# A change to a kernel

A Trainium2 kernel in raw Bass. Each change is traced through the code before it is run; then its result is given, and at the end why.

## The inputs

From the reference program:

~~~python
kernel_name = 'mk_gnn_preln_d1_gnn_r8_42dbf4'
_drawn_inputs = setup_inputs
def setup_inputs(seed: int=0):
    np.random.seed(seed)
    _w = jnp.asarray
    def _rec_inputs():
        import jax
        import jax.numpy as jnp
        _gk = jax.random.key(seed)
        x = -0.0003713 + 1 * jax.random.normal(jax.random.fold_in(_gk, 1), (12500, 128), jnp.float32)
        src = jax.random.randint(jax.random.fold_in(_gk, 2), (200000,), 0, 12500, jnp.int32)
        dst = jax.random.randint(jax.random.fold_in(_gk, 3), (200000,), 0, 12500, jnp.int32)
        _o = jnp.argsort(dst, stable=True)
        src = src[_o]
        dst = dst[_o]
        edge_weight = jax.random.uniform(jax.random.fold_in(_gk, 12), (200000,), jnp.float32, 0.0, 0.999999)
        return (x, src, dst, edge_weight)
    x, src, dst, edge_weight = _rec_inputs()
    def _L0_gnn_setup():
        import jax
        import jax.numpy as jnp
        import numpy as np
        N = 12500
        D = 128
        M = 200000
        TOPK = 16
        DECAY_LAMBDA = 1.0
        key = jax.random.key(seed)
        ks = jax.random.split(key, 7)
        scale = 1.0 / np.sqrt(D)
        return {'node_feats': jax.random.normal(ks[0], (N, D), jnp.float32), 'edge_index': jax.random.randint(ks[1], (2, M), 0, N, dtype=jnp.int64), 'edge_dt': jax.random.uniform(ks[2], (M,), jnp.float32), 'W_self': jax.random.normal(ks[3], (D, D), jnp.float32) * scale, 'W_msg': jax.random.normal(ks[4], (D, D), jnp.float32) * scale, 'W_Q': jax.random.normal(ks[5], (D, D), jnp.float32) * scale, 'W_K': jax.random.normal(ks[6], (D, D), jnp.float32) * scale}
    _L0_gnn_all = _L0_gnn_setup()
    _L0_gnn_in = {k: v for k, v in _L0_gnn_all.items() if k in ('W_self', 'W_msg', 'W_Q', 'W_K')}
    del _L0_gnn_all
    return {'x': x, 'src': src, 'dst': dst, 'edge_weight': edge_weight, 'L0_gnn_W_self': _L0_gnn_in['W_self'], 'L0_gnn_W_msg': _L0_gnn_in['W_msg'], 'L0_gnn_W_Q': _L0_gnn_in['W_Q'], 'L0_gnn_W_K': _L0_gnn_in['W_K']}
def setup_inputs(seed=0):
    import zlib
    import numpy as np
    out = dict(_drawn_inputs(seed))
    spreads = {}
    factors = {}
    for name, (base, spread) in spreads.items():
        noise = np.random.default_rng([zlib.crc32(name.encode()), seed]).standard_normal(out[name].shape)
        drawn = base * np.exp(spread * noise) if base else spread * noise
        out[name] = jnp.asarray(drawn.astype(out[name].dtype))
    for name, factor in factors.items():
        out[name] = (out[name] * factor).astype(out[name].dtype)
    return out
~~~

## The kernel

This version passes the check below. Parts that the changes do not touch are left out, as marked.

~~~python
import itertools
import concourse.bass as bass
from concourse import mybir
from contextlib import ExitStack
class Line:
    def __init__(self, sem, names):
        self.sem, self.names = sem, names
        self.done = 0
    def mark(self, ins, b, name):
        at = b * len(self.names) + self.names.index(name)
        assert at == self.done, (b, name, self.done)
        self.done += 1
        ins.then_inc(self.sem, 1)
    def at(self, b, name):
        return b * len(self.names) + self.names.index(name) + 1
    def wait(self, eng, b, name):
        if b >= 0:
            eng.wait_ge(self.sem, self.at(b, name))
def gnn_kernel(nc, x, src, dst, ew, w_self, w_msg, w_q, w_k, out):
    f32, i32, bf16, i16 = mybir.dt.float32, mybir.dt.int32, mybir.dt.bfloat16, mybir.dt.int16
    ALU, ACT, AX = mybir.AluOpType, mybir.ActivationFunctionType, mybir.AxisListType
    N, D, M = 12500, 128, 200000
    NB, B = 125, 100
    T, TP, SLOT = 18, 18, 48
    DW = 3 * SLOT + 2
    CAP = T * 128
    RUN = 1600
    NR = M // RUN
    CUT = 400
    MP = M + CAP
    ROWS = 98
    SCALE = 1.0 / D ** 0.5
    NEG = -3.0e38
    TAKEN = -3.4e38
    LEAST = -2.0e38
    TINY = 1.0e-30
    EPS = 1e-5
    GG = [4, 4, 4, 2, 4]
    GQ = [4, 4, 4, 4, 2]
    OC = [0, 6, 12, 18]
    RED = [8, 10]
    GP = [5, 5, 4, 4]
    SURE = 16
    AHEAD = 8
    CH = [16, 16, 16, 16, 16, 18]
    NCH = len(CH)
    C0 = [sum(CH[:c]) for c in range(NCH + 1)]
    RAW = 4
    NE = 7
    NI = 6
    LEAD_AT = 79
    LEAD_LESS = 34
    NM = 3
    PIECE = 4
    LEAD = 5
    CP = [1, 1, 1, 1, 1, 5]
    H = nc.dram_tensor("H_table", [N, D], f32, kind="Internal").ap()
    D16 = nc.dram_tensor("D16_table", [1, MP], i16, kind="Internal").ap()
    META = nc.dram_tensor("META_table", [4, MP], f32, kind="Internal").ap()
    ctx = ExitStack()
    with ctx:
        def sb(name, shape, dt=f32):
            return ctx.enter_context(nc.sbuf_tensor(name, shape, dt))
        def pb(name):
            return ctx.enter_context(nc.psum_tensor(name, [128, 512], f32))
        def sem(name):
            return ctx.enter_context(nc.semaphore(name))
# ... lines 68 to 76 left out
        A = sb("A", [128, 128])
        WsT = sb("WsT", [128, 128])
# ... lines 79 to 81 left out
        X = sb("X", [128, ROWS, 128])
# ... lines 83 to 95 left out
        Z = sb("Z", [128, 2 * T * 128])
# ... lines 97 to 115 left out
        MR = [sb(f"MR{q}", [128, 128]) for q in range(NM)]
        dec_ = [sb(f"dec{q}", [128, TP]) for q in range(NI)]
# ... lines 118 to 121 left out
        hT = [sb(f"hT{q}", [128, 128]) for q in range(5)]
        G3 = [sb(f"G3{q}", [128, 3, 128], bf16) for q in range(2)]
        Gr = sb("Gr", [128, 128])
        Et = [sb(f"E{q}", [128, T * 128]) for q in range(2)] + [Z[:, 0:T * 128], Z[:, T * 128:2 * T * 128]] + [
            X[:, a:a + T, :].rearrange("p t d -> p (t d)") for a in (26 - T, 26, 26 + T)]
        P = X[:, 26 + 2 * T:26 + 3 * T, :].rearrange("p t d -> p (t d)")
        junk = X[:, 26 + 3 * T:26 + 4 * T, :].rearrange("p t d -> p (t d)")
        OT = [sb(f"OT{q}", [128, T, 128], bf16) for q in range(3)]
        O = [sb(f"O{q}", [128, T * 128], bf16) for q in range(3)]
        D01 = [sb(f"D01{q}", [128, T, SLOT], bf16) for q in range(NI)]
        Dm = sb("Dm", [128, T, DW], bf16)
        DmW = Dm[:, :, :].rearrange("p t c -> p (t c)").bitcast(f32).rearrange("p (t c) -> p t c", t=T)
        srct = Z[0:NR, RUN:2 * RUN]
        dect = sb("dect", [NR, RUN])
        XL = X[0:NR, 73:98, :].rearrange("p r d -> p (r d)")
# ... lines 137 to 142 left out
        sd = [sb(f"sd{q}", [128, TP]) for q in range(2)]
        s2 = sb("s2", [128, TP, 2], bf16)
        s2w = s2[:, :, :].rearrange("p t k -> p (t k)").bitcast(f32)
        sr = sb("sr", [128, TP])
# ... lines 147 to 150 left out
        DEG = sb("DEG", [128, B])
        CNT = sb("CNT", [128, B])
# ... lines 153 to 162 left out
        V = sb("V", [128, 2])
# ... lines 164 to 167 left out
        Us = sb("Us", [128, 128])
        Os = sb("Os", [128, 128])
        ob = [sb(f"ob{q}", [128, 128]) for q in range(2)]
        def weighted(b):
            return P if b < B - 1 else junk
        hot = X[:, 16, 0:B]
# ... lines 174 to 177 left out
        FM = sb("FM", [128, 4])
# ... lines 179 to 182 left out
        FE, FOT, FO, GF, DG, FW, FP, UA, EQ, KP, CU = (X[:, k, :] for k in range(11))
        C1, C2 = X[:, 12:14, :].rearrange("p a b -> p (a b)"), X[:, 14:16, :].rearrange("p a b -> p (a b)")
        FC = 16 + 128
        pAW = pb("pAW")
        pA, pW = pAW[:, 0:128], pAW[:, 128:128 + 6 * T].rearrange("p (t i v) -> p t i v", i=3, v=2)
        pBC = pb("pBC")
        pB, pC = pBC[:, 0:128], pBC[:, 128:256]
        pG = [pb(f"pG{g}") for g in range(3)]
        pS = pb("pS")
        pHM, pL = pS[:, 160:160 + TP], pS[:, 192:192 + TP]
        pU = pb("pU")
        pO = pU[:, 128:256]
        pM = pU[:, 256:384]
        pT = pb("pT")
        def gx(g):
            return pG[g][:, :] if g < 3 else pS[:, 256:512] if g == 3 else pT[:, :]
        s_x = [sem(f"s_x{c}") for c in range(NCH)]
        s_w = sem("s_w")
        s_dst = sem("s_dst")
        s_src = sem("s_src")
        s_ew = sem("s_ew")
        s_io = sem("s_io")
        s_v = sem("s_v")
        s_a = sem("s_a")
# ... lines 207 to 219 left out
        s_er = sem("s_er")
        s_gp = [sem(f"s_gp{k}") for k in range(AHEAD)]
        s_relay = sem("s_relay")
        s_fl = sem("s_fl")
        s_fg = sem("s_fg")
        s_tick = sem("s_tick")
        SEL = ["deg", "pen", "Shm", "Sl", "Sm", "m8a", "top", "mr1", "m8b", "thr", "cnt", "Vh", "Vr", "Vm", "Vl"]
        VM = Line(sem("VM"), [f"s{g}" for g in range(5)] + ["r0", "r1", "sd", "sh", "sr", "sm", "sl", "sw", "D"])
        VW = Line(sem("VW"), SEL + ["we", "dx", "ge", "w", "rec"])
        VF = Line(sem("VF"), ["mix", "fin"])
        VA = Line(sem("VA"), ["idx", "dec", "D01"])
        VB = Line(sem("VB"), ["Gr", "Gl"])
        VO = Line(sem("VO"), ["O0", "O1", "O2"])
        PG = Line(sem("PG"), ["Gx0", "Gx1", "Gx2", "Gx3"])
        PX = Line(sem("PX"), ["Gx4"])
        PT = Line(sem("PT"), [f"T{g}" for g in range(5)])
        PM = Line(sem("PM"), ["self", "agg0", "agg1", "agg2", "agg3", "out"])
        PS_ = Line(sem("PSc"), ["Sc"])
        PW = Line(sem("PW"), ["Wx"])
        PA = Line(sem("PA"), ["mT"])
        PB = Line(sem("PB"), ["hT", "G"])
        LP = Line(sem("LP"), ["P2", "P3"])
        AC = Line(sem("AC"), ["cp"])
        AX_ = Line(sem("AX"), ["den"])
        AE = Line(sem("AE"), ["ed"])
        AT = Line(sem("AT"), [f"T{g}" for g in range(5)])
        AU = Line(sem("AU"), ["self", "U"])
        AM = Line(sem("AM"), ["P0", "P1", "P2", "P3"])
        AB = Line(sem("AB"), ["hT", "Gh", "Gm"])
# ... lines 249 to 251 left out
        def landed(eng, b, t):
            if b >= 0:
                k = t % AHEAD
                eng.wait_ge(s_gp[k], 16 * ((1 if k < 2 else 2) * b + t // AHEAD + (0 if k == 1 else 1)))
        class Once:
            def __init__(self, sm, names):
                self.sem, self.names, self.done = sm, names, 0
            def mark(self, ins, name):
                assert self.names[self.done] == name, (name, self.names[self.done])
                self.done += 1
                ins.then_inc(self.sem, 1)
            def wait(self, eng, name):
                eng.wait_ge(self.sem, self.names.index(name) + 1)
# ... lines 265 to 274 left out
        VS = Once(s_v, vn)
# ... lines 276 to 278 left out
        AS = Once(s_a, an + ["A", "WsT", "WmT", f"h{NCH - 1}", "zero2"] + [f"{k}{b}" for b in range(RAW) for k in ("rsqrt", "raw")])
        PS = Once(s_p, ["src0", "smp", "last", "rb", "A", "WsT", "WmT"])
        IO = Once(s_io, ["iota", "pidx", "boff", "boffp", "thr", "eid", "cmask"])
# ... lines 282 to 291 left out
        RUNS = [(0, 112), (112, NR)]
        R_ = slice(0, NB)
        def step(engine, fn, dmas=0):
            return ("step", engine, fn, dmas)
        def repeat(kind, steps):
            return (kind, None, steps, 0)
        def fetch(e, v):
            for k in (0, 1, 3):
                last = e.dma_start(FM[:, k:k + 1], META[k, bass.ds(v["e0"], 128)].rearrange("(p a) -> p a", a=1),
                                   allow_slow_non_contiguous=True).then_inc(s_fl, 16)
            return last
        SCORES = [
            step("SP", fetch, 3),
            step("DVE", lambda e, v: (e.tensor_copy(fidx[:, :], FM[:, 0:1]),
                                      e.tensor_tensor(fdl[:, :], FM[:, 1:2], bcol[:, :], ALU.subtract))[-1]),
# ... lines 307 to 309 left out
            step("DVE", lambda e, v: e.tensor_scalar(FOT, iota[:, :], fdl[:, 0:1], None, ALU.is_equal)),
# ... lines 311 to 313 left out
            step("DVE", lambda e, v: e.tensor_tensor_reduce(out=DG, in0=FE, in1=pB[:, 0:128], scale=1.0, scalar=0.0,
                                                            op0=ALU.mult, op1=ALU.add, accum_out=fs[:, 0:1])),
            step("DVE", lambda e, v: e.tensor_tensor(fs[:, 1:2], fs[:, 0:1], FM[:, 3:4], ALU.mult)),
            step("DVE", lambda e, v: e.tensor_scalar(DG, ident[:, :], fs[:, 1:2], None, ALU.mult)),
            step("PE", lambda e, v: e.matmul(pS[R_, 0:128], lhsT=FOT[:, R_], rhs=DG, start=True, stop=True)),
            step("DVE", lambda e, v: e.tensor_scalar(EQ[R_, :], FO[R_, :], 1.0, -NEG, ALU.subtract, ALU.mult)),
            step("DVE", lambda e, v: e.tensor_tensor(C1[R_, 16:FC], pS[R_, 0:128], EQ[R_, :], ALU.add)),
        ]
        BEST = [
# ... lines 323 to 325 left out
            step("DVE", lambda e, v: e.tensor_copy(C1[R_, 0:16], v8[R_, 0:16])),
        ]
        MIX = [
            step("DVE", lambda e, v: (e.scalar_tensor_tensor(EQ[R_, :], C1[R_, 16:FC], v8[R_, 15:16], FO[R_, :], ALU.is_equal, ALU.mult),
                                      e.tensor_scalar(KP[R_, :], C1[R_, 16:FC], v8[R_, 15:16], None, ALU.is_gt))[-1]),
            step("DVE", lambda e, v: e.tensor_tensor_scan(CU[R_, :], EQ[R_, :], EQ[R_, :], tie[R_, 0:1], ALU.add, ALU.max)),
            step("DVE", lambda e, v: e.tensor_copy(tie[R_, 0:1], CU[R_, 127:128])),
            step("DVE", lambda e, v: e.scalar_tensor_tensor(EQ[R_, :], CU[R_, :], tie[R_, 1:2], EQ[R_, :], ALU.is_le, ALU.mult)),
            step("DVE", lambda e, v: e.tensor_tensor(KP[R_, :], KP[R_, :], EQ[R_, :], ALU.add)),
            step("ACT", lambda e, v: e.activation(FW[R_, :], C1[R_, 16:FC], ACT.Exp, bias=neg[R_, :])),
            step("DVE", lambda e, v: e.scalar_tensor_tensor(FW[R_, :], FW[R_, :], rden[R_, 0:1], KP[R_, :], ALU.mult, ALU.mult)),
# ... lines 337 to 339 left out
            step("DVE", lambda e, v: e.tensor_tensor(UA[:, R_], UA[:, R_], pU[:, R_], ALU.add)),
        ]
        HEAVY = [
# ... lines 343 to 351 left out
            step("DVE", lambda e, v: e.tensor_scalar(neg[R_, :], v8[R_, 0:1], -1.0, None, ALU.mult)),
            step("ACT", lambda e, v: e.activation(ex[R_, 0:16], v8[R_, 0:16], ACT.Exp, bias=neg[R_, :])),
            step("DVE", lambda e, v: e.tensor_scalar(wk[R_, 0:16], v8[R_, 0:16], v8[R_, 15:16], None, ALU.is_equal)),
            step("DVE", lambda e, v: e.tensor_reduce(tie[R_, 1:2], wk[R_, 0:16], AX.X, ALU.add)),
            step("DVE", lambda e, v: e.tensor_reduce(den[R_, :], ex[R_, 0:16], AX.X, ALU.add)),
# ... lines 357 to 360 left out
            step("DVE", lambda e, v: e.scalar_tensor_tensor(ob[0][R_, :], pO[R_, :], 0.0, xb[0][R_, :], ALU.max, ALU.add)),
            step("SP", lambda e, v: e.dma_start(out[bass.ds(v["b"] * NB, NB), :], ob[0][R_, :]).then_inc(s_fl, 16), 1),
        ]
        FLAGS = [
            step("DVE", lambda e, v: e.tensor_scalar(hot[R_, :], CNT[R_, :], float(SURE), None, ALU.is_gt)),
            step("DVE", lambda e, v: e.scalar_tensor_tensor(hot[R_, :], DEG[R_, :], float(SLOT), hot[R_, :], ALU.is_gt, ALU.max)),
            step("PE", lambda e, v: e.matmul(pS[0:1, 0:B], lhsT=ones[R_, :], rhs=hot[R_, :], start=True, stop=True)),
            step("DVE", lambda e, v: (e.tensor_scalar(hrow[:, 0:B], pS[0:1, 0:B], 0.0, None, ALU.is_gt),
                                      e.tensor_tensor(hrow[:, B:2 * B], rbf[0:1, 1:B + 1], alf[0:1, 0:B], ALU.subtract),
                                      e.tensor_tensor(hrow[:, 2 * B:3 * B], alf[0:1, 1:B + 1], alf[0:1, 0:B], ALU.subtract))[-1]),
            step("DVE", lambda e, v: (e.tensor_scalar(hgap[:, 1:B + 1], hrow[:, 2 * B:3 * B], float((T - 1) * 128), None, ALU.is_gt),
                                      e.tensor_scalar(hnone[:, 1:B + 1], hrow[:, 2 * B:3 * B], 0.0, None, ALU.is_equal),
                                      e.memset(hgap[:, 0:1], 0.0), e.memset(hnone[:, 0:1], 0.0))[-1]),
            step("DVE", lambda e, v: e.tensor_tensor_scan(hlost[:, 0:B], hnone[:, 0:B], hgap[:, 0:B], 0.0, ALU.mult, ALU.max)),
            step("DVE", lambda e, v: e.scalar_tensor_tensor(hrow[:, 2 * B:3 * B], hrow[:, B:2 * B], float(CAP),
                                                            hrow[:, 0:B], ALU.is_gt, ALU.max)),
            step("DVE", lambda e, v: e.tensor_tensor(hrow[:, 2 * B:3 * B], hrow[:, 2 * B:3 * B], hlost[:, 0:B], ALU.max)),
            step("DVE", lambda e, v: e.tensor_reduce(hrow[:, 3 * B:3 * B + 1], hrow[:, 2 * B:3 * B], AX.X, ALU.add)),
            step("DVE", lambda e, v: (e.tensor_copy(hint[:, 0:B], hrow[:, 2 * B:3 * B]),
                                      e.tensor_copy(hint[:, B:B + 1], hrow[:, 3 * B:3 * B + 1]))[-1]),
        ]
        CLOSE = [step("SP", None)]
        def relay(eng, me):
# ... lines 384 to 386 left out
            v = {}
            def held(sm, value):
                eng.wait_ge(sm, value)
                eng.sem_inc(s_tick, 1)
            def walk(steps):
# ... lines 392 to 437 left out
        def _(eng):
            eng.dma_start(ms[:, :], src[0:T * 128].rearrange("(t e) -> t e", e=128)).then_inc(s_ms, 16)
            for p, q in RUNS:
                eng.dma_start(rawi[p:q, 1:], dst2[p:q, :]).then_inc(s_dst, 16)
            eng.dma_start(rawi[1:NR, 0:1], dst2[0:NR - 1, RUN - 1:RUN], allow_slow_non_contiguous=True).then_inc(s_dst, 16)
            def pieces(c):
                return [(0, 112, r, min(r + PIECE, C0[c + 1])) for r in range(C0[c], C0[c + 1], PIECE)] + [(112, 127, C0[c], C0[c + 1])]
            def load_rows(c):
                a, z = C0[c], C0[c + 1]
                for p, q, u, v in pieces(c):
                    eng.dma_start(X[p:q, u:v, :], xr[p:q, u:v, :]).then_inc(s_x[c], 16)
                eng.dma_start(X[127:128, a:z, :], x[tail + a:tail + z, :].rearrange("(p r) d -> p r d", p=1)).then_inc(s_x[c], 16)
# ... lines 450 to 454 left out
            def meta(b):
                q = b % NM
                PA.wait(eng, b - NM, "mT")
                r = eng.value_load(alrow[0:1, b:b + 1], min_val=0, max_val=M)
                for k in (0, 2, 3):
                    eng.dma_start(MR[q][32 * k:32 * k + T, :],
                                  META[k, bass.ds(r, CAP)].rearrange("(t e) -> t e", e=128)).then_inc(s_mr[q], 16)
            def spread(b):
                q = b % 2
                VO.wait(eng, b - 2, "O2")
                r = eng.value_load(alrow[0:1, b:b + 1], min_val=0, max_val=M)
                eng.dma_start(dB[q][:, :], D16[0:1, bass.ds(r, CAP)].to_broadcast([128, CAP])).then_inc(s_db[q], 16)
            def load_h(b):
                q = b % 2
                PB.wait(eng, b - 2, "hT")
                eng.dma_start(hb[q][0:NB, :], H[b * NB:(b + 1) * NB, :]).then_inc(s_hb[q], 16)
            def load_x(b):
                q = b % 2
                VF.wait(eng, b - 2, "fin")
                eng.dma_start(xb[q][0:NB, :], x[b * NB:(b + 1) * NB, :]).then_inc(s_xb[q], 16)
            def store(b):
                VF.wait(eng, b, "fin")
                eng.dma_start(out[b * NB:(b + 1) * NB, :], ob[b % 2][0:NB, :]).then_inc(s_st[b % 2], 16)
            VS.wait(eng, "cp")
# ... lines 479 to 528 left out
            def stored():
                eng.wait_ge(s_late, 32)
                eng.wait_ge(s_st[0], 16 * (B // 2))
                eng.wait_ge(s_st[1], 16 * (B // 2))
# ... lines 533 to 535 left out
        def _(eng):
# ... lines 537 to 545 left out
            def gather(b, t, signal):
                q = b % NE
                return eng.indirect_dma_start(
                    out=Et[q][:, t * 128:(t + 1) * 128], out_offset=None, in_=x if b < RAW else H,
                    in_offset=bass.IndirectOffsetOnAxis(ap=idx[b % NI][:, t:t + 1], axis=0)).then_inc(signal, 16)
            total = eng.alloc_register("total")
            eng.reg_mov(total, 0)
            def edges_of(b):
                r0 = eng.value_load(alrow[0:1, b:b + 1], min_val=0, max_val=M)
                r1 = eng.value_load(alrow[0:1, b + 1:b + 2], min_val=0, max_val=M)
                return eng.snap(r1 - r0, min_val=0, max_val=M)
            def in_step(b, t):
# ... lines 558 to 561 left out
                elif 1 < u < 6:
                    PM.wait(eng, a - 3, f"agg{u - 2}")
                elif u == 6:
                    AU.wait(eng, a - 3, "U")
                elif u == 7:
                    PT.wait(eng, a, "T0")
# ... lines 568 to 577 left out
                elif u == 13:
                    VM.wait(eng, a - 1, "D")
                elif u == 14:
                    PG.wait(eng, a, "Gx3")
                elif u == 15:
                    VF.wait(eng, a - 3, "fin")
            n = None
            for b in range(B):
                VA.wait(eng, b, "idx")
                in_step(b, 1)
                PM.wait(eng, b - NE, "agg3")
                if b == 2:
                    AS.wait(eng, "zero1")
                if b == RAW:
                    eng.wait_ge(s_ht, 16 * nht)
                    AS.wait(eng, "zero2")
                AC.wait(eng, b - NE, "cp")
                if b > 0:
                    for t in range(SURE, T):
# ... lines 597 to 630 left out
        def _(eng):
# ... lines 632 to 692 left out
            def norms(c):
# ... lines 694 to 704 left out
                VS.mark(eng.tensor_scalar(rows, rows, 0.0, None, ALU.max), f"h{c}")
            def run(*parts):
                parts = list(parts)
                while parts:
                    parts = [p for p in parts if next(p, "end") != "end"]
            R = slice(0, NB)
            def prep_meta(b):
                q = b % NI
                PA.wait(eng, b, "mT")
                if b > 0:
                    yield VA.mark(eng.tensor_copy(idx[q][:, :], pA[:, 0:TP]), b, "idx")
                yield VA.mark(eng.tensor_copy(dec_[q][:, :], pA[:, 96:96 + TP]), b, "dec")
                yield VA.mark(eng.tensor_tensor(D01[q][:, :, :], iota[:, 0:SLOT].unsqueeze(1).to_broadcast([128, T, SLOT]),
                                                pA[:, 64:64 + TP].unsqueeze(2).to_broadcast([128, T, SLOT]),
                                                ALU.is_equal), b, "D01")
# ... lines 720 to 765 left out
            def raw_norm(b):
                f = 1 if b else 0
                mean_ = rmean[:, b, f:]
                AS.wait(eng, f"rsqrt{b}")
                VS.mark(eng.reciprocal(rrstd[:, b, f:], rrstd[:, b, f:]), f"rrstd{b}")
                VS.wait(eng, f"rrstd{b}")
                VS.mark(eng.scalar_tensor_tensor(rnmr[:, b, f:], mean_, -1.0, rrstd[:, b, f:], ALU.mult, ALU.mult), f"rnmr{b}")
            def rest_of_g(b):
                AB.wait(eng, b, "Gh")
                VB.wait(eng, b - 1, "Gl")
                yield VB.mark(eng.tensor_tensor(Gr[R, :], pB[R, :], G3[b % 2][R, 0, :], ALU.subtract), b, "Gr")
                AB.wait(eng, b, "Gm")
                yield VB.mark(eng.tensor_tensor(G3[b % 2][R, 2, :], Gr[R, :], G3[b % 2][R, 1, :], ALU.subtract), b, "Gl")
            def nodes_of(b):
                q = b % 2
                eng.wait_ge(s_db[q], 16 * (b // 2 + 1))
                PW.wait(eng, b - 3, "Wx")
                for k in range(3):
                    yield VO.mark(eng.tensor_scalar(O[b % 3][:, OC[k] * 128:OC[k + 1] * 128], dB[q][:, OC[k] * 128:OC[k + 1] * 128],
                                                    boffp[:, b:b + 1], None, ALU.is_equal), b, f"O{k}")
            def finish(b):
                q = b % 2
                PM.wait(eng, b, "out")
                eng.wait_ge(s_xb[q], 16 * (b // 2 + 1))
                if b >= 2:
                    eng.wait_ge(s_st[q], 16 * (b // 2))
                VW.wait(eng, b, "rec")
                yield VF.mark(eng.scalar_tensor_tensor(ob[q][R, :], pM[R, :], rd[R, q:q + 1], Os[R, :], ALU.mult, ALU.add), b, "mix")
                VF.wait(eng, b, "mix")
                yield VF.mark(eng.scalar_tensor_tensor(ob[q][R, :], ob[q][R, :], 0.0, xb[q][R, :], ALU.max, ALU.add), b, "fin")
            def scores(b):
                if b < RAW:
                    AS.wait(eng, f"raw{b}")
                for g in range(5):
                    if g == 0:
                        eng.wait_ge(s_er, b + 1)
                    for t in range(max(g0[g], 0 if b == 0 else 2), min(g0[g] + GG[g], SURE)):
                        if t != 1:
                            landed(eng, b, t)
                    if g < 4:
                        PG.wait(eng, b, f"Gx{g}")
                    else:
                        PX.wait(eng, b, "Gx4")
                    c0, n = g0[g] * 128, GG[g] * 128
                    if g == 3:
                        PS_.wait(eng, b - 1, "Sc")
                    yield VM.mark(eng.tensor_tensor(junk[:, c0:c0 + n], Et[b % NE][:, c0:c0 + n], gx(g)[:, 0:n], ALU.mult), b, f"s{g}")
                t = 0
                for k in range(2):
                    n = RED[k]
                    VM.wait(eng, b, "s1" if k == 0 else "s4")
                    yield VM.mark(eng.tensor_reduce(s[:, t:t + n], junk[:, t * 128:(t + n) * 128].rearrange("p (t d) -> p t d", d=128),
                                                    AX.X, ALU.add), b, f"r{k}")
                    t += n
            def split_scores(b):
                sv = sd[b % 2]
                VM.wait(eng, b, "r1")
                yield VM.mark(eng.tensor_tensor(sv[:, :], s[:, :], dec_[b % NI][:, :], ALU.mult), b, "sd")
                VM.wait(eng, b, "sd")
                yield VM.mark(eng.tensor_copy(s2[:, :, 1], sv[:, :]), b, "sh")
                VM.wait(eng, b, "sh")
                yield VM.mark(eng.tensor_tensor(sr[:, :], sv[:, :], s2[:, :, 1], ALU.subtract), b, "sr")
                VM.wait(eng, b, "sr")
                yield VM.mark(eng.tensor_copy(s2[:, :, 0], sr[:, :]), b, "sm")
                VM.wait(eng, b, "sm")
                yield VM.mark(eng.tensor_tensor(pL, sr[:, :], s2[:, :, 0], ALU.subtract), b, "sl")
                yield VM.mark(eng.tensor_copy(pHM, s2w), b, "sw")
            def spread_scores(b):
                PS_.wait(eng, b - 1, "Sc")
                VM.wait(eng, b, "sw")
                eng.tensor_tensor(DmW[:, :, 0:SLOT], D01[b % NI][:, :, :],
                                  pHM.unsqueeze(2).to_broadcast([128, T, SLOT]), ALU.mult)
                yield
                yield VM.mark(eng.tensor_tensor(Dm[:, :, 2 * SLOT:3 * SLOT], D01[b % NI][:, :, :],
                                                pL.unsqueeze(2).to_broadcast([128, T, SLOT]), ALU.mult), b, "D")
            def choose(b):
                def sel(name, ins):
                    VW.mark(ins, b, name)
                def after(name):
                    VW.wait(eng, b, name)
                PS_.wait(eng, b, "Sc")
                yield sel("deg", eng.tensor_copy(DEG[R, b:b + 1], pS[R, 3 * SLOT:3 * SLOT + 1]))
                after("deg")
                yield sel("pen", eng.tensor_scalar(pen[R, :], iota[R, 0:SLOT], DEG[R, b:b + 1], NEG, ALU.is_ge, ALU.mult))
                after("pen")
                yield sel("Shm", eng.tensor_reduce(S2[R, :], pS[R, 0:2 * SLOT].rearrange("p (j i) -> p j i", i=2), AX.X, ALU.add))
                after("Shm")
                yield sel("Sl", eng.tensor_tensor(over[R, :], pS[R, 2 * SLOT:3 * SLOT], S2[R, :], ALU.add))
                after("Sl")
                yield sel("Sm", eng.tensor_tensor(Sm[R, :], over[R, :], pen[R, :], ALU.add))
                after("Sm")
                yield sel("m8a", eng.max(v8[R, 0:8], Sm[R, :]))
                after("m8a")
                yield sel("top", eng.tensor_scalar(V[R, 0:1], v8[R, 0:1], -1.0, None, ALU.mult))
                yield sel("mr1", eng.match_replace(S2[R, :], v8[R, 0:8], Sm[R, :], TAKEN))
                after("mr1")
                yield sel("m8b", eng.max(v8[R, 8:16], S2[R, :]))
                after("m8b")
                yield sel("thr", eng.tensor_scalar(V[R, 1:2], v8[R, 15:16], LEAST, TINY, ALU.max, ALU.subtract))
                after("thr")
                yield sel("cnt", eng.tensor_scalar(over[R, :], Sm[R, :], V[R, 1:2], 0.0, ALU.is_ge, ALU.add,
                                                   accum_out=CNT[R, b:b + 1]))
                after("thr")
                yield sel("Vh", eng.tensor_copy(V3[R, 0, :], V[R, :]))
                after("Vh")
                yield sel("Vr", eng.tensor_tensor(Vr[R, :], V[R, :], V3[R, 0, :], ALU.subtract))
                after("Vr")
                yield sel("Vm", eng.tensor_copy(V3[R, 1, :], Vr[R, :]))
                after("Vm")
                yield sel("Vl", eng.tensor_tensor(V3[R, 2, :], Vr[R, :], V3[R, 1, :], ALU.subtract))
            def weights(b):
                eng.wait_ge(PW.sem, PW.at(b, "Wx"))
                yield VW.mark(eng.tensor_reduce(we[:, :, :], pW.rearrange("p t i v -> p t v i"), AX.X, ALU.add), b, "we")
                VW.wait(eng, b, "we")
                yield VW.mark(eng.tensor_tensor(dx[:, :], sd[b % 2][:, :], we[:, :, 0], ALU.add), b, "dx")
                yield VW.mark(eng.tensor_tensor(ge[:, :], sd[b % 2][:, :], we[:, :, 1], ALU.is_ge), b, "ge")
                VW.wait(eng, b, "ge")
                eng.wait_ge(AE.sem, AE.at(b, "ed"))
                AM.wait(eng, b - 1, "P3")
                yield VW.mark(eng.tensor_tensor(w[:, :], ge[:, :], ed[:, :], ALU.mult), b, "w")
                eng.wait_ge(AX_.sem, AX_.at(b, "den"))
                yield VW.mark(eng.reciprocal(rd[R, b % 2:b % 2 + 1], den[R, :]), b, "rec")
            def then(*parts):
                for p in parts:
                    yield from p
            def some(b, part):
                return part(b) if 0 <= b < B else iter(())
            raw_var(0)
            raw_norm(0)
            run(nodes_of(0))
            run(rest_of_g(0))
            raw_var(1)
            run(nodes_of(1))
            raw_norm(1)
            run(rest_of_g(1))
            walk, general = relay(eng, "DVE")
            for b in range(B + 2):
                picks = some(b - 1, choose)
                if b < B:
                    AC.wait(eng, b - 1, "cp")
                now = then(some(b, scores), some(b, split_scores))
                if b == B - 1:
                    run(itertools.islice(now, 3), picks)
                    run(some(b - 1, weights))
                    run(some(b - 2, finish))
                elif b < B:
                    for _ in range(3):
                        next(now)
                run(now, picks, some(b + LEAD, prep_meta))
                run(some(b, spread_scores))
                later_g = some(b + 2, rest_of_g)
                next(later_g, None)
                if b == B:
                    eng.sem_inc(s_relay, 1)
                    walk(FLAGS[:2])
                if b != B - 1:
                    run(some(b - 1, weights))
                if b == B:
                    c = b - 1
                    VW.wait(eng, c, "w")
                    for g in (2, 3):
                        for t in range(p0[g], p0[g] + GP[g]):
                            last = eng.tensor_scalar(weighted(c)[:, t * 128:t * 128 + NB], OT[c % 3][:, t, 0:NB], w[:, t:t + 1], None, ALU.mult)
                        LP.mark(last, 0, f"P{g}")
                    run(some(b - 2, finish))
# ... lines 931 to 940 left out
        def _(eng):
            def put(row, tile):
                for p, q in RUNS:
                    eng.dma_start(META[row, 0:M].rearrange("(p r) -> p r", r=RUN)[p:q, :], tile[p:q, :]).then_inc(s_mt, 16)
# ... lines 945 to 964 left out
            def root(c):
                a, z = C0[c], C0[c + 1]
                VS.wait(eng, f"var{c}")
                AS.mark(eng.activation(rstd[:, a:z], var[:, a:z], ACT.Sqrt, bias=epsc[:, :], scale=1.0 / D), f"sq{c}")
            def apply(c):
                VS.wait(eng, f"nmr{c}")
                for r in range(C0[c] + CP[c], C0[c + 1]):
                    last = eng.activation(X[:, r, :], X[:, r, :], ACT.Relu, bias=nmr[:, r:r + 1], scale=rstd[:, r:r + 1])
                AS.mark(last, f"h{c}")
            def clear(buffers, name):
                for q in buffers:
                    last = eng.activation(Et[q][:, 16 * 128:], zc[:, 0:1].to_broadcast([128, (T - 16) * 128]), ACT.Copy)
                AS.mark(last, name)
# ... lines 978 to 995 left out
            def raw_root(b):
                f = 1 if b else 0
                VS.wait(eng, f"rvar{b}")
                AS.mark(eng.activation(rrstd[:, b, f:], rvar[:, b, f:], ACT.Sqrt, bias=epsc[:, :], scale=1.0 / D), f"rsqrt{b}")
            def raw_apply(b):
                f = 1 if b else 0
                VS.wait(eng, f"rnmr{b}")
                for t in range(f, T):
                    rows = Et[b][:, t * 128:(t + 1) * 128]
                    last = eng.activation(rows, rows, ACT.Relu, bias=rnmr[:, b, t:t + 1], scale=rrstd[:, b, t:t + 1])
                AS.mark(last, f"raw{b}")
            def turn(b):
                PM.wait(eng, b - 5, "out")
                eng.wait_ge(PB.sem, PB.at(b, "hT"))
                AB.mark(eng.activation(hT[b % 5][:, 0:NB], pC[:, 0:NB], ACT.Copy), b, "hT")
            def split(b):
                q = b % 2
                eng.wait_ge(PB.sem, PB.at(b, "G"))
                PG.wait(eng, b - 2, "Gx3")
                PX.wait(eng, b - 2, "Gx4")
                AB.mark(eng.activation(G3[q][0:NB, 0, :], pB[0:NB, :], ACT.Copy), b, "Gh")
            def split_rest(b):
                VB.wait(eng, b, "Gr")
                AB.mark(eng.activation(G3[b % 2][0:NB, 1, :], Gr[0:NB, :], ACT.Copy), b, "Gm")
            def turned_nodes(b, g):
                eng.wait_ge(PT.sem, PT.at(b, f"T{g}"))
                AT.mark(eng.activation(OT[b % 3][:, q0[g]:q0[g] + GQ[g], :].rearrange("p t n -> p (t n)"),
                                       pT[:, 0:GQ[g] * 128], ACT.Copy), b, f"T{g}")
            def share(b):
                for t in range(SURE - AHEAD, SURE):
                    landed(eng, b - 1, t)
                eng.wait_ge(s_er, b)
                PM.wait(eng, b - NE, "agg3")
                at = eng.value_load(cprow[0:1, b:b + 1], min_val=0, max_val=(T - 1) * 128)
                AC.mark(eng.activation(Et[b % NE][:, 0:128], Et[(b - 1) % NE][:, bass.ds(at, 128)], ACT.Copy), b - 1, "cp")
            VS.wait(eng, "cp")
            def mixed(b):
                PM.wait(eng, b, "agg3")
                AU.mark(eng.activation(Os[0:NB, :], pO[0:NB, :], ACT.Copy), b, "self")
                AU.mark(eng.activation(Us[:, 0:NB], pU[:, 0:NB], ACT.Copy), b, "U")
            def best(b):
                eng.wait_ge(VW.sem, VW.at(b, "m8b"))
                AX_.mark(eng.activation(ex[0:NB, 0:16], v8[0:NB, :], ACT.Exp, bias=V[0:NB, 0:1], accum_out=den[0:NB, :]), b, "den")
            def above(b):
                eng.wait_ge(VW.sem, VW.at(b, "dx"))
                AE.mark(eng.activation(ed[:, :], dx[:, :], ACT.Exp), b, "ed")
            def shares_of(c, g):
                for t in range(p0[g], p0[g] + GP[g]):
                    last = eng.activation(weighted(c)[:, t * 128:t * 128 + NB], OT[c % 3][:, t, 0:NB], ACT.Copy, scale=w[:, t:t + 1])
                AM.mark(last, c, f"P{g}")
            raw_root(0)
# ... lines 1047 to 1061 left out
            for b in range(B + 2):
# ... lines 1063 to 1083 left out
                if 0 <= c < B:
                    above(c)
                    VW.wait(eng, c, "w")
                    if c < B - 1:
                        PM.wait(eng, c - 1, "agg3")
                for g in range(4):
                    if 0 <= c < B and (c < B - 1 or g < 2):
# ... lines 1091 to 1099 left out
        def _(eng):
# ... lines 1101 to 1113 left out
            def prep_a(b):
                q = b % NM
                eng.wait_ge(s_mr[q], 48 * (b // NM + 1))
                VA.wait(eng, b - 1, "D01")
                PA.mark(eng.transpose(pA, MR[q][:, :], ident[:, :]), b, "mT")
            def turn(b):
                q = b % 2
                eng.wait_ge(s_hb[q], 16 * (b // 2 + 1))
                VB.wait(eng, b - 1, "Gr")
                PB.mark(eng.transpose(pC[:, 0:NB], hb[q][0:NB, :], ident[0:NB, 0:NB]), b, "hT")
            def project(b):
                AB.wait(eng, b, "hT")
                PB.mark(eng.matmul(pB[0:NB, :], lhsT=hT[b % 5][:, 0:NB], rhs=A[:, :], start=True, stop=True), b, "G")
            def expand(b, g):
                for k in range(GG[g]):
                    t = g0[g] + k
                    for i in range(3):
                        last = eng.matmul(gx(g)[:, k * 128:(k + 1) * 128], lhsT=O[b % 3][0:NB, t * 128:(t + 1) * 128],
                                          rhs=G3[b % 2][0:NB, i, :], start=(i == 0), stop=(i == 2))
                return last
            def turn_nodes(b, g):
                if g == 0:
                    VM.wait(eng, b - 1, "s4")
                else:
                    AT.wait(eng, b, f"T{g - 1}")
                for k in range(GQ[g]):
                    t = q0[g] + k
                    last = eng.matmul(pT[:, k * 128:(k + 1) * 128], lhsT=O[b % 3][0:NB, t * 128:(t + 1) * 128],
                                      rhs=identb[0:NB, :], start=True, stop=True)
                PT.mark(last, b, f"T{g}")
            def output(d):
                AU.wait(eng, d, "U")
                PM.mark(eng.matmul(pM[0:NB, :], lhsT=Us[:, 0:NB], rhs=WmT[:, :], start=True, stop=True), d, "out")
            def gather_weights(b):
                VW.wait(eng, b, "Vl")
                VW.wait(eng, b - 1, "we")
                for t in range(T):
                    last = eng.matmul(pW[:, t, :, :].rearrange("p i v -> p (i v)"), lhsT=O[b % 3][0:NB, t * 128:(t + 1) * 128],
                                      rhs=V3[0:NB, :, :].rearrange("p i v -> p (i v)"), start=True, stop=True)
                PW.mark(last, b, "Wx")
            def aggregate(d):
                VF.wait(eng, d - 1, "fin")
                PM.mark(eng.matmul(pO[0:NB, :], lhsT=hT[d % 5][:, 0:NB], rhs=WsT[:, :], start=True, stop=True), d, "self")
                for k, g in enumerate((0, 1, 2, 3) if d < B - 1 else (2, 0, 3, 1)):
                    if d < B - 1 or g < 2:
                        AM.wait(eng, d, f"P{g}")
                    else:
                        LP.wait(eng, 0, f"P{g}")
                    for t in range(p0[g], p0[g] + GP[g]):
                        last = eng.matmul(pU[:, 0:NB], lhsT=Et[d % NE][:, t * 128:(t + 1) * 128], rhs=weighted(d)[:, t * 128:t * 128 + NB],
                                          start=(k == 0 and t == p0[g]), stop=(k == 3 and t == p0[g] + GP[g] - 1))
                    PM.mark(last, d, f"agg{k}")
            def scatter_scores(b):
                VM.wait(eng, b, "D")
                for t in range(T):
                    last = eng.matmul(pS[:, 0:3 * SLOT + 1], lhsT=OT[b % 3][:, t, :], rhs=Dm[:, t, 0:3 * SLOT + 1], start=(t == 0), stop=(t == T - 1))
                PS_.mark(last, b, "Sc")
            VA.wait(eng, 0, "idx")
            for b in range(LEAD):
                prep_a(b)
            eng.wait_ge(s_w, 64)
            PS.mark(eng.matmul(pB, lhsT=wts[:, 0, :], rhs=wts[:, 1, :], start=True, stop=True), "A")
            PS.mark(eng.transpose(pG[2][:, 0:128], wts[:, 2, :], ident[:, :]), "WsT")
            PS.mark(eng.transpose(pT[:, 0:128], wts[:, 3, :], ident[:, :]), "WmT")
            AS.wait(eng, "WmT")
# ... lines 1179 to 1192 left out
            for b in range(B + 2):
# ... lines 1194 to 1206 left out
                if d >= 0:
                    output(d)
                if b + 1 < B:
                    turn_nodes(b + 1, 2)
                    PG.mark(expand(b + 1, 2), b + 1, "Gx2")
                    turn_nodes(b + 1, 3)
                if 0 <= c < B:
                    gather_weights(c)
                if b == B - 1:
                    aggregate(c)
                if b + 1 < B:
                    turn_nodes(b + 1, 4)
                if b < B:
                    VM.wait(eng, b, "D")
                    if b + 1 < B:
                        PG.mark(expand(b + 1, 3), b + 1, "Gx3")
                    scatter_scores(b)
                if b + LEAD + 1 < B:
                    VW.wait(eng, c, "we")
                    prep_a(b + LEAD + 1)
                if b + 1 < B:
                    AT.wait(eng, b + 1, "T4")
                    PX.mark(expand(b + 1, 4), b + 1, "Gx4")
                if b == B:
                    walk(FLAGS)
                if 0 <= c < B and b != B - 1:
                    aggregate(c)
            general()
_INS = ["x", "src", "dst", "edge_weight", "L0_gnn_W_self", "L0_gnn_W_msg", "L0_gnn_W_Q", "L0_gnn_W_K"]
def kernel(**inputs):
# ... lines 1237 to 1242 left out
    for name in _INS:
        a = _np.ascontiguousarray(inputs[name])
        arrays[f"in_{name}"] = a
        args.append(nc.dram_tensor(f"in_{name}", a.shape, _mybir.dt.from_np(a.dtype), kind="ExternalInput").ap())
    args.append(nc.dram_tensor("out_0", (12500, 128), _mybir.dt.float32, kind="ExternalOutput").ap())
# ... lines 1248 to 1251 left out
~~~

## The check

Each version is built for the chip and then run in the instruction-level simulator with its race detector on. The run must end, and the outputs must be finite and agree with the reference within bounds. A version can fail by a data race, a semaphore race, a deadlock, NaN or inf, wrong values, a read of memory that it has not written, or a refusal by the build. The simulator fills memory that was never written with NaN and refuses most reads of bytes that still belong to an earlier tile.

## Change 1, to the kernel above

~~~diff
--- before.py
+++ after.py
@@ -54,6 +54,7 @@
     PIECE = 4
     LEAD = 5
     CP = [1, 1, 1, 1, 1, 5]
+    EARLY = 12
     H = nc.dram_tensor("H_table", [N, D], f32, kind="Internal").ap()
     D16 = nc.dram_tensor("D16_table", [1, MP], i16, kind="Internal").ap()
     META = nc.dram_tensor("META_table", [4, MP], f32, kind="Internal").ap()
@@ -190,10 +191,13 @@
         pG = [pb(f"pG{g}") for g in range(3)]
         pS = pb("pS")
         pHM, pL = pS[:, 160:160 + TP], pS[:, 192:192 + TP]
+        pHM9, pL9 = pBC[:, 256:256 + TP], pBC[:, 288:288 + TP]
         pU = pb("pU")
         pO = pU[:, 128:256]
         pM = pU[:, 256:384]
         pT = pb("pT")
+        def sums(d):
+            return pU if d < B - 1 else pG[0]
         def gx(g):
             return pG[g][:, :] if g < 3 else pS[:, 256:512] if g == 3 else pT[:, :]
         s_x = [sem(f"s_x{c}") for c in range(NCH)]
@@ -226,6 +230,7 @@
         SEL = ["deg", "pen", "Shm", "Sl", "Sm", "m8a", "top", "mr1", "m8b", "thr", "cnt", "Vh", "Vr", "Vm", "Vl"]
         VM = Line(sem("VM"), [f"s{g}" for g in range(5)] + ["r0", "r1", "sd", "sh", "sr", "sm", "sl", "sw", "D"])
         VW = Line(sem("VW"), SEL + ["we", "dx", "ge", "w", "rec"])
+        VE = Line(sem("VE"), ["r", "sd", "sh", "sr", "sm", "sl", "sw", "D"])
         VF = Line(sem("VF"), ["mix", "fin"])
         VA = Line(sem("VA"), ["idx", "dec", "D01"])
         VB = Line(sem("VB"), ["Gr", "Gl"])
@@ -810,6 +815,8 @@
                     if g == 3:
                         PS_.wait(eng, b - 1, "Sc")
                     yield VM.mark(eng.tensor_tensor(junk[:, c0:c0 + n], Et[b % NE][:, c0:c0 + n], gx(g)[:, 0:n], ALU.mult), b, f"s{g}")
+                if b == B - 1:
+                    return
                 t = 0
                 for k in range(2):
                     n = RED[k]
@@ -838,6 +845,56 @@
                 yield
                 yield VM.mark(eng.tensor_tensor(Dm[:, :, 2 * SLOT:3 * SLOT], D01[b % NI][:, :, :],
                                                 pL.unsqueeze(2).to_broadcast([128, T, SLOT]), ALU.mult), b, "D")
+            def last_early(b):
+                a = slice(0, EARLY)
+                sv = sd[b % 2]
+                VM.wait(eng, b, "s2")
+                yield VE.mark(eng.tensor_reduce(s[:, a], junk[:, 0:EARLY * 128].rearrange("p (t d) -> p t d", d=128), AX.X, ALU.add), 0, "r")
+                VE.wait(eng, 0, "r")
+                yield VE.mark(eng.tensor_tensor(sv[:, a], s[:, a], dec_[b % NI][:, a], ALU.mult), 0, "sd")
+                VE.wait(eng, 0, "sd")
+                yield VE.mark(eng.tensor_copy(s2[:, a, 1], sv[:, a]), 0, "sh")
+                VE.wait(eng, 0, "sh")
+                yield VE.mark(eng.tensor_tensor(sr[:, a], sv[:, a], s2[:, a, 1], ALU.subtract), 0, "sr")
+                VE.wait(eng, 0, "sr")
+                yield VE.mark(eng.tensor_copy(s2[:, a, 0], sr[:, a]), 0, "sm")
+                VE.wait(eng, 0, "sm")
+                yield VE.mark(eng.tensor_tensor(pL[:, a], sr[:, a], s2[:, a, 0], ALU.subtract), 0, "sl")
+                yield VE.mark(eng.tensor_copy(pHM[:, a], s2w[:, a]), 0, "sw")
+                PS_.wait(eng, b - 1, "Sc")
+                VE.wait(eng, 0, "sw")
+                eng.tensor_tensor(DmW[:, a, 0:SLOT], D01[b % NI][:, a, :],
+                                  pHM[:, a].unsqueeze(2).to_broadcast([128, EARLY, SLOT]), ALU.mult)
+                yield
+                yield VE.mark(eng.tensor_tensor(Dm[:, a, 2 * SLOT:3 * SLOT], D01[b % NI][:, a, :],
+                                                pL[:, a].unsqueeze(2).to_broadcast([128, EARLY, SLOT]), ALU.mult), 0, "D")
+            def last_late(b):
+                z = slice(EARLY, T)
+                n = T - EARLY
+                sv = sd[b % 2]
+                t = EARLY
+                for k, m in enumerate((2, 4)):
+                    VM.wait(eng, b, "s4")
+                    yield VM.mark(eng.tensor_reduce(s[:, t:t + m], junk[:, t * 128:(t + m) * 128].rearrange("p (t d) -> p t d", d=128),
+                                                    AX.X, ALU.add), b, f"r{k}")
+                    t += m
+                VM.wait(eng, b, "r1")
+                yield VM.mark(eng.tensor_tensor(sv[:, z], s[:, z], dec_[b % NI][:, z], ALU.mult), b, "sd")
+                VM.wait(eng, b, "sd")
+                yield VM.mark(eng.tensor_copy(s2[:, z, 1], sv[:, z]), b, "sh")
+                VM.wait(eng, b, "sh")
+                yield VM.mark(eng.tensor_tensor(sr[:, z], sv[:, z], s2[:, z, 1], ALU.subtract), b, "sr")
+                VM.wait(eng, b, "sr")
+                yield VM.mark(eng.tensor_copy(s2[:, z, 0], sr[:, z]), b, "sm")
+                VM.wait(eng, b, "sm")
+                yield VM.mark(eng.tensor_tensor(pL9[:, z], sr[:, z], s2[:, z, 0], ALU.subtract), b, "sl")
+                yield VM.mark(eng.tensor_copy(pHM9[:, z], s2w[:, z]), b, "sw")
+                VM.wait(eng, b, "sw")
+                eng.tensor_tensor(DmW[:, z, 0:SLOT], D01[b % NI][:, z, :],
+                                  pHM9[:, z].unsqueeze(2).to_broadcast([128, n, SLOT]), ALU.mult)
+                yield
+                yield VM.mark(eng.tensor_tensor(Dm[:, z, 2 * SLOT:3 * SLOT], D01[b % NI][:, z, :],
+                                                pL9[:, z].unsqueeze(2).to_broadcast([128, n, SLOT]), ALU.mult), b, "D")
             def choose(b):
                 def sel(name, ins):
                     VW.mark(ins, b, name)
@@ -903,16 +960,18 @@
                 picks = some(b - 1, choose)
                 if b < B:
                     AC.wait(eng, b - 1, "cp")
-                now = then(some(b, scores), some(b, split_scores))
+                now = then(some(b, scores), some(b, split_scores if b < B - 1 else last_late))
                 if b == B - 1:
                     run(itertools.islice(now, 3), picks)
                     run(some(b - 1, weights))
+                    run(last_early(b))
                     run(some(b - 2, finish))
                 elif b < B:
                     for _ in range(3):
                         next(now)
                 run(now, picks, some(b + LEAD, prep_meta))
-                run(some(b, spread_scores))
+                if b < B - 1:
+                    run(some(b, spread_scores))
                 later_g = some(b + 2, rest_of_g)
                 next(later_g, None)
                 if b == B:
@@ -1031,8 +1090,10 @@
             VS.wait(eng, "cp")
             def mixed(b):
                 PM.wait(eng, b, "agg3")
-                AU.mark(eng.activation(Os[0:NB, :], pO[0:NB, :], ACT.Copy), b, "self")
-                AU.mark(eng.activation(Us[:, 0:NB], pU[:, 0:NB], ACT.Copy), b, "U")
+                if b == B - 1:
+                    VF.wait(eng, b - 1, "fin")
+                AU.mark(eng.activation(Os[0:NB, :], sums(b)[0:NB, 128:256], ACT.Copy), b, "self")
+                AU.mark(eng.activation(Us[:, 0:NB], sums(b)[:, 0:NB], ACT.Copy), b, "U")
             def best(b):
                 eng.wait_ge(VW.sem, VW.at(b, "m8b"))
                 AX_.mark(eng.activation(ex[0:NB, 0:16], v8[0:NB, :], ACT.Exp, bias=V[0:NB, 0:1], accum_out=den[0:NB, :]), b, "den")
@@ -1151,21 +1212,29 @@
                     last = eng.matmul(pW[:, t, :, :].rearrange("p i v -> p (i v)"), lhsT=O[b % 3][0:NB, t * 128:(t + 1) * 128],
                                       rhs=V3[0:NB, :, :].rearrange("p i v -> p (i v)"), start=True, stop=True)
                 PW.mark(last, b, "Wx")
-            def aggregate(d):
-                VF.wait(eng, d - 1, "fin")
-                PM.mark(eng.matmul(pO[0:NB, :], lhsT=hT[d % 5][:, 0:NB], rhs=WsT[:, :], start=True, stop=True), d, "self")
-                for k, g in enumerate((0, 1, 2, 3) if d < B - 1 else (2, 0, 3, 1)):
+            def aggregate(d, part=slice(0, 4)):
+                if part.start == 0:
+                    if d < B - 1:
+                        VF.wait(eng, d - 1, "fin")
+                    else:
+                        VM.wait(eng, d, "s4")
+                    PM.mark(eng.matmul(sums(d)[0:NB, 128:256], lhsT=hT[d % 5][:, 0:NB], rhs=WsT[:, :], start=True, stop=True), d, "self")
+                for k, g in list(enumerate((0, 1, 2, 3) if d < B - 1 else (2, 0, 3, 1)))[part]:
                     if d < B - 1 or g < 2:
                         AM.wait(eng, d, f"P{g}")
                     else:
                         LP.wait(eng, 0, f"P{g}")
                     for t in range(p0[g], p0[g] + GP[g]):
-                        last = eng.matmul(pU[:, 0:NB], lhsT=Et[d % NE][:, t * 128:(t + 1) * 128], rhs=weighted(d)[:, t * 128:t * 128 + NB],
+                        last = eng.matmul(sums(d)[:, 0:NB], lhsT=Et[d % NE][:, t * 128:(t + 1) * 128], rhs=weighted(d)[:, t * 128:t * 128 + NB],
                                           start=(k == 0 and t == p0[g]), stop=(k == 3 and t == p0[g] + GP[g] - 1))
                     PM.mark(last, d, f"agg{k}")
             def scatter_scores(b):
-                VM.wait(eng, b, "D")
+                if b == B - 1:
+                    VE.wait(eng, 0, "D")
+                    VM.wait(eng, b, "s3")
                 for t in range(T):
+                    if t == (0 if b < B - 1 else EARLY):
+                        VM.wait(eng, b, "D")
                     last = eng.matmul(pS[:, 0:3 * SLOT + 1], lhsT=OT[b % 3][:, t, :], rhs=Dm[:, t, 0:3 * SLOT + 1], start=(t == 0), stop=(t == T - 1))
                 PS_.mark(last, b, "Sc")
             VA.wait(eng, 0, "idx")
@@ -1213,14 +1282,16 @@
                 if 0 <= c < B:
                     gather_weights(c)
                 if b == B - 1:
-                    aggregate(c)
+                    aggregate(c, slice(0, 2))
                 if b + 1 < B:
                     turn_nodes(b + 1, 4)
                 if b < B:
-                    VM.wait(eng, b, "D")
                     if b + 1 < B:
+                        VM.wait(eng, b, "D")
                         PG.mark(expand(b + 1, 3), b + 1, "Gx3")
                     scatter_scores(b)
+                if b == B - 1:
+                    aggregate(c, slice(2, 4))
                 if b + LEAD + 1 < B:
                     VW.wait(eng, c, "we")
                     prep_a(b + LEAD + 1)
~~~

### Trace

1. The diff in order.
 - It adds `EARLY = 12`.
 - It adds `pHM9, pL9` in bank `pBC` (columns 256..273 and 288..305) and `sums(d)`: `pU` for d<99, `pG[0]` for d=99.
 - It adds Line `VE`, one more semaphore with eight names.
 - `scores(99)` returns after `s4`; `last_early` and `last_late` replace the reductions, `split_scores` and `spread_scores` of block 99 (`s`, `sd`, `sr`, `s2`, `Dm`, banks `pS` and `pBC`).
 - The DVE loop calls them.
 - `mixed(99)` waits `fin` of 98 and reads `sums`.
 - `aggregate` is split by `part`, and for d=99 it waits `s4` in place of `fin`.
 - `scatter_scores(99)` waits `VE D` and `VM s3`, then `VM D` at t=12.
 - The PE loop splits `aggregate(98)` around that scatter and moves a `VM.wait` on `D`.

2. Line order. `Line.mark` asserts order at build time. VM of block 99 receives s0..s4 from `scores`, then r0, r1, sd, sh, sr, sm, sl, sw, D from `last_late`: the 14 names in order. VE receives r, sd, sh, sr, sm, sl, sw, D with b=0, giving values 1..8. PM: iteration 99 marks out(97), self(98), agg0, agg1, then agg2, agg3 (98) after the scatter; iteration 100 marks out(98), then self..agg3 (99); iteration 101 marks out(99). No assertion trips.

3. Generators. At b=99 `islice(now, 3)` takes s0, s1, s2 beside `picks`. Then come weights(98), `last_early`, finish(97), and `run(now, ...)` resumes at s3. `GG=[4,4,4,2,4]`, so s0..s2 cover t=0..11, exactly `EARLY`; s3 covers 12,13 and s4 covers 14..17. `last_late` reduces m=2 from 12 and m=4 from 14, up to 18. Every column of `s` is filled once. For b≥100 `some` gives an empty iterator.

4. Is anything of block 98 overwritten by `last_early`? It opens with `VM.wait(eng, b, "s2")`, a count beyond `D` of 98, so the block-98 reads of `s`, `sr`, `s2w`, `pHM`, `pL` are complete. `sd[1]` was last read by weights(97), whose `dx` and `ge` precede on the DVE, with later VW waits past them. `Dm` is read by PE until Sc(98), and `PS_.wait(eng, b - 1, "Sc")` stands before the first `Dm` write. Each RAW step inside has its VE wait. `sl` carries no wait of its own, but `VE.wait(0,"sw")` is a higher count.

5. Bank `pS` during `last_early`: does PE write it while DVE writes `pHM[:, 0:12]`? PE's pS work is Gx3(99) and Sc(98), both in iteration 98; `choose(98)` already waited Sc(98), issued after Gx3(99). The next is scatter(99), which waits `VE D`, after both multiplies that read `pHM` and `pL`. The first is unmarked; the Trainium skill states VectorE is strict FIFO and does not start a next op before the pipe empties, so the marked second one covers it. Then `VM s3` covers the DVE read of `pS[:, 256:512]`. After s3, DVE uses `pT` for s4 and `pBC` for the late scalars, and returns to pS only in `choose(99)` behind Sc(99). The choose(98) reads of pS are covered by `VW Vl`, awaited in `gather_weights(98)`. The bank is exclusive to PE throughout the scatter.

6. Bank `pBC`: can PE or ACT be in it when `sl` and `sw` of `last_late` write columns 300.. and 268..? Its users are `turn`, `project`, `split` and `rest_of_g`, whose last block is 99. DVE ran `rest_of_g(99)` at b=97, waiting `Gh`, so G(99) was written and ACT's Gh read had ended; hT(99) precedes G(99) through `AB.wait hT`. Nothing prints a later use before `general`. The reads of `pHM9[:, z]` and `pL9[:, z]` cover exactly the columns just written, behind `VM sw`. Both are fp32 writes, legal in PSUM from VectorE.

7. `Dm` while PE scatters t=0..11: the late writes touch `DmW[:, 12:18, 0:48]` and `Dm[:, 12:18, 96:144]`, other bytes than those being read. At t=12 PE waits `VM D`. Accumulation starts at t=0 and stops at t=17 in one group; no other start falls in pS between. `OT` of 99 was ordered by `AT.wait(..., "T4")` in iteration 98.

8. Split `aggregate(98)`. k=0 starts and k=3 stops; the scatter between them is in another bank, and output(98) comes later, so no start clears pU's bits midway. `part.start == 0` keeps the `fin` wait and self for the first half only.

9. `sums(99)=pG[0]`. Columns 0:99 and 128:255 were last read by s0(99), and `VM s4` lies after that. No expansion follows block 99. The self matmul's start, then k=0's start, clear the bits; the sums that follow land on columns 0:99. This is the same flag order as in `pU`, with columns disjoint from self, whose data remain. `VM s4` does not protect pU, but no pU write occurs in aggregate(99).

10. What did the removed `fin(98)` wait protect? Its dependents are `Os` and pU's pM. finish(98) reads `Os` and `pM`; `mixed(99)` now waits `fin` of 98 before writing `Os`, and output(99) waits `AU U` of 99, after it. `Us`, read by output(98), is safe: mixed(99) waits agg3(99), later on PM than out(98). The read of pG[0] by ACT comes after agg3(99), and no printed matmul writes there afterwards in the ordinary path.

11. Deadlock trace. DVE at b=99 needs Wx(98): PE gives it after out(97). `last_early` needs only Sc(98). finish(97) needs out(97), already issued before aggregate. PE's first half needs fin(97) and P0, P1 of 98, which need w(98), before `last_early`. Scatter needs VE D, s3 and late D; s3 and s4 need Gx3 and Gx4 from iteration 98. Second half: P2, P3 of 98 need no Sc(99). At b=100, finish(98) needs out(98), hence U(98), hence agg3(98). LP marks precede finish(98), and aggregate(99) needs LP and AM. mixed(99) waits fin(98), which on the DVE stands behind choose and weights of block 99 and the first two FLAGS steps; what these need of PE comes before aggregate(99). No cycle. Placement of the calls in ACT's left-out loop lines, `walk` and `general` are not printed.

12. Moved `VM D` wait: for b<99 it still precedes Gx3, and scatter repeats it at t=0. `weighted(99)=junk`: the ACT and DVE writes follow w(99), which follows all reductions.

13. No fault was found in the printed lines. The riskiest new access is PE's early scatter into pS beside live DVE work; `VE.wait(0,"D")` with `VM.wait(b,"s3")` closes it, and the late scalars moved to pBC keep DVE away. The forecast is a pass, with the remaining doubt in the left-out lines.

Verdict before the run: it passes the check (chance of passing: 88 in 100).

### Result

The version passed the check. It also gave the right result on a Trainium2 chip.

## Why change 1 passed

A near version failed with a data race:

~~~text
PsumBankConflict: PSUM bank conflict (core 0): PE WRITE(pS) and the earlier DVE READ(pS) both use PSUM bank 5, partitions 0-31, and nothing orders them: the earlier instruction is DVE instruction #4772 and engine PE is only synchronized with DVE instructions through #4771.
Prior Instruction I-27184 : DVE TensorTensor wait:S[PSc]>=99 out=[dt.float32@X_set+11776:[[12544, 128], [1, 256]]] in=[dt.float32@E1_set+1536:[[2304, 128], [1, 256]], dt.float32@pS_set+256:[[512, 128], [1, 256]]] op=AluOpType.mult  update:S[VM]++1
[cut]
~~~

From that version to this one (the hunks that bear on the fault; 3 others are left out):

~~~diff
--- before.py
+++ after.py
@@ -192,8 +192,11 @@
         pS = pb("pS")
         pHM, pL = pS[:, 160:160 + TP], pS[:, 192:192 + TP]
+        pHM9, pL9 = pBC[:, 256:256 + TP], pBC[:, 288:288 + TP]
         pU = pb("pU")
         pO = pU[:, 128:256]
         pM = pU[:, 256:384]
         pT = pb("pT")
+        def sums(d):
+            return pU if d < B - 1 else pG[0]
         def gx(g):
             return pG[g][:, :] if g < 3 else pS[:, 256:512] if g == 3 else pT[:, :]
@@ -885,12 +888,12 @@
                 yield VM.mark(eng.tensor_copy(s2[:, z, 0], sr[:, z]), b, "sm")
                 VM.wait(eng, b, "sm")
-                yield VM.mark(eng.tensor_tensor(pL[:, z], sr[:, z], s2[:, z, 0], ALU.subtract), b, "sl")
-                yield VM.mark(eng.tensor_copy(pHM[:, z], s2w[:, z]), b, "sw")
+                yield VM.mark(eng.tensor_tensor(pL9[:, z], sr[:, z], s2[:, z, 0], ALU.subtract), b, "sl")
+                yield VM.mark(eng.tensor_copy(pHM9[:, z], s2w[:, z]), b, "sw")
                 VM.wait(eng, b, "sw")
                 eng.tensor_tensor(DmW[:, z, 0:SLOT], D01[b % NI][:, z, :],
-                                  pHM[:, z].unsqueeze(2).to_broadcast([128, n, SLOT]), ALU.mult)
+                                  pHM9[:, z].unsqueeze(2).to_broadcast([128, n, SLOT]), ALU.mult)
                 yield
                 yield VM.mark(eng.tensor_tensor(Dm[:, z, 2 * SLOT:3 * SLOT], D01[b % NI][:, z, :],
-                                                pL[:, z].unsqueeze(2).to_broadcast([128, n, SLOT]), ALU.mult), b, "D")
+                                                pL9[:, z].unsqueeze(2).to_broadcast([128, n, SLOT]), ALU.mult), b, "D")
             def choose(b):
                 def sel(name, ins):
@@ -1227,4 +1232,5 @@
                 if b == B - 1:
                     VE.wait(eng, 0, "D")
+                    VM.wait(eng, b, "s3")
                 for t in range(T):
                     if t == (0 if b < B - 1 else EARLY):
~~~

The place most easily broken is bank `pS` during block 99's split scatter. `scatter_scores(99)` may start its first 12 matmuls after `VE.wait(eng, 0, "D")`, yet `last_early` ends before DVE issues s3, and `gx(3)` is `pS[:, 256:512]`. The near version had only the VE wait. Its message shows PE WRITE(pS) against DVE #4772, a multiply reading pS at offset 256, 256 columns, with output offset 11776 = 10240 + 12·128: that is s3 of block 99. PE was synchronized only through #4771, likely `fin` of 97, which DVE issues just before s3. `VM.wait(eng, b, "s3")` adds that order.

The rule comes from the message and from the Trainium skill's PSUM page: two engines must not use one bank and quadrant together, whatever the columns.

Past s3 another pS user remained: the late `sl`, `sw` and `D`, which in the near version used `pL` and `pHM` beside the running matmuls. Moving them to `pL9`, `pHM9` in `pBC` removes that; the near run stopped earlier, so this second conflict is not run. In the kernel before the change, PE's `VM.wait(eng, b, "D")` came before the whole scatter and covered s3 and the scalars.

The trace in hindsight. Steps 5 and 6 decided it: `VM s3` covers the DVE read of pS, and the late scalars are in `pBC`.

Step 9 is false in "Columns 0:99" and "land on columns 0:99": the matmuls write `sums(d)[:, 0:NB]` with `NB` = 125, so columns 0 to 124; 99 is the block number. They are still disjoint from self at 128:256.

Step 5 overstates "does not start a next op before the pipe empties": the skill's VectorE page adds that a next op that is not held starts earlier. Strict FIFO for VectorE's queue is stated on the PSUM page.

In step 6, the `sl` and `sw` that write columns 300.. and 268.. of `pBC` are those of `last_late`; `last_early` writes `pL` and `pHM` in `pS`.

Step 11's doubt about ACT's left-out loop lines, `walk` and `general` is settled for this run by the pass.

To carry over. When a matmul group is started after only part of its operands are ready, list every other engine's access to that PSUM bank issued after the partial signal, including reads of unrelated columns, and check that a wait or a change of bank covers each.
